# A change to a kernel

A Trainium2 kernel in raw Bass. Each change is traced through the code before it is run; then its result is given, and at the end why.

## The kernel

This version passes the check below. Parts that the changes do not touch are left out, as marked.

~~~python
from contextlib import ExitStack
import numpy as np
import concourse.bass as bass
from concourse import mybir
ALU = mybir.AluOpType
ACT = mybir.ActivationFunctionType
AX = mybir.AxisListType.X
F32 = mybir.dt.float32
BF16 = mybir.dt.bfloat16
U32 = mybir.dt.uint32
I32 = mybir.dt.int32
U8 = mybir.dt.uint8
P = 128
B, S, D = 16, 256, 128
KV = 64
H, DK = 16, 8
TOK = B * S
G = 2
T = G * S
NT = T // P
ITERS = B // G
# ... lines 22 to 28 left out
        self.name, self.sem, self.place, self.total, self.next = name, {}, {}, {}, {}
        for engine, names in steps.items():
# ... lines 31 to 35 left out
    def up(self, engine, step):
        assert self.place[engine, step] == self.next[engine], (self.name, engine, step)
        self.next[engine] = (self.next[engine] + 1) % self.total[engine]
        return self.sem[engine], 1
    def done(self, engine, step, n):
        return self.sem[engine], n * self.total[engine] + self.place[engine, step] + 1
def tile_steps(*names):
    return " ".join(f"{name}{i}" for name in names for i in range(NT))
WEIGHTS = {
# ... lines 45 to 59 left out
COLUMNS = ["ss_b", "gate_b", "fin_b", "l2x_bq", "l2x_bk", "l2x_bv", "l2x_bo", "ret_bq", "ret_bk", "ret_bqs", "ret_bks", "ret_bg0", "ret_bg1", "ret_bo",
# ... lines 61 to 65 left out
    at, out = 0, {}
# ... lines 67 to 73 left out
CH = 3
QG = 2 * CH + 1
TINY = 1e-30
class WeightQuant:
    def __init__(self, ctx, nc, mem, natural, scales):
        self.mem, self.natural, self.scales = mem, natural, scales
        self.sig = Signals(ctx, nc, "weights", dve="max min max_d min_d amax scale inv norm norm_d magic whole",
                           pe="first second", act="copy0 copy1 copy2")
    def dve(self, dve):
        m, sg, nat, sc = self.mem, self.sig, self.natural, self.scales
# ... lines 84 to 104 left out
        m, sg = self.mem, self.sig
# ... lines 106 to 114 left out
        m, sg = self.mem, self.sig
# ... lines 116 to 123 left out
    def __init__(self, ctx, nc, name, buf, clip):
        self.buf, self.clip = buf, clip
        self.sig = Signals(ctx, nc, name, dve="max min amax product scale inv", pool="all", act="sigmoid")
    def act(self, act):
        act.activation(self.buf[:, 3:4], self.clip, ACT.Sigmoid).then_inc(*self.sig.up("act", "sigmoid"))
    def pool(self, pool):
        b = self.buf
        pool.wait_ge(*self.sig.done("dve", "amax", 0))
        pool.partition_all_reduce(b[:, 2:3], b[:, 0:1], P, bass.bass_isa.ReduceOp.max)\
            .then_inc(*self.sig.up("pool", "all"))
    def dve(self, dve, source, negated=False):
        b, sg = self.buf, self.sig
        first, second = source if negated else (source, source)
# ... lines 137 to 156 left out
    def __init__(self, ctx, nc, mem, xscale, wscales):
        self.mem, self.xscale, self.wscales = mem, xscale, wscales
        self.setup = Signals(ctx, nc, "up_setup", dve="scales run negative")
        self.sig = Signals(ctx, nc, "up", pe="p0 p1 p2", act="s0 s1 s2 save",
                           dve="q1 q2 q3 u0 n0 u1 n1 u2 n2")
# ... lines 162 to 174 left out
        m, sg = self.mem, self.sig
# ... lines 176 to 192 left out
        m, sg = self.mem, self.sig
# ... lines 194 to 200 left out
        m, sg = self.mem, self.sig
# ... lines 202 to 209 left out
    def __init__(self, ctx, nc, mem, hscale, wscales):
        self.mem, self.hscale, self.wscales = mem, hscale, wscales
        self.setup = Signals(ctx, nc, "down_setup", dve="scale")
# ... lines 213 to 216 left out
SEG, DIL = 64, 4
SEGS = S // SEG
NEAR = SEG // DIL
PAIRS = 8
EXPERTS = 8
# ... lines 222 to 229 left out
        self.mem, self.probs, self.tri, self.bits = mem, probs, tri, bits
# ... lines 231 to 249 left out
        bank = m.Z[:, 0:n]
# ... lines 251 to 263 left out
        for it in range(BITS):
# ... lines 265 to 281 left out
        before, total, scan, out = (x.rearrange("p (t e) -> p t e", e=EXPERTS) for x in work)
# ... lines 283 to 363 left out
        for it in range(BITS):
# ... lines 365 to 392 left out
class Experts:
    ROW = D + EXPERTS
    BUFFERS = 3
    def __init__(self, ctx, nc, mem, w1, b1, w2, b2, gain, shift, rows, total):
        self.mem, self.w1, self.b1, self.w2, self.b2, self.gain, self.shift = mem, w1, b1, w2, b2, gain, shift
        self.rows, self.total = rows, total
# ... lines 399 to 534 left out
PAD = P + S
class LongKernel:
    def __init__(self, ctx, nc, mem, w, stored):
        self.mem, self.w, self.stored = mem, w, stored
        self.sig = Signals(ctx, nc, "long_kernel", pe="k", act="decay rate env sin",
                           dve="freq arg turns turns2 r1 r2 r3 abs quarter modes prod zero k")
    def act(self, act):
        w, m, sg = self.w, self.mem, self.sig
# ... lines 543 to 549 left out
    def dve(self, dve):
        w, m, sg = self.w, self.mem, self.sig
# ... lines 552 to 555 left out
        dve.tensor_scalar(arg, w["steps"], m.modes[:, 2:3], None, ALU.mult).then_inc(*sg.up("dve", "arg"))
# ... lines 557 to 561 left out
        for i, part in enumerate((TURN, TURN2, TURN3)):
# ... lines 563 to 574 left out
        dve.tensor_copy(m.kernel_pad[:, P:], m.Z[:, 0:S]).then_inc(*sg.up("dve", "k"))
    def pe(self, pe):
        m, sg = self.mem, self.sig
        pe.wait_ge(*sg.done("dve", "prod", 0))
        pe.matmul(m.Z[:, 0:S], m.mode_prod[:, :], m.mode_arg[:, :], start=True, stop=True).then_inc(*sg.up("pe", "k"))
# ... lines 580 to 621 stand in the diff
def weave(ahead, behind, ticks, lag=LAG):
    for _ in range(lag):
        next(ahead)
    done, counts = object(), [lag, 0]
# ... lines 626 to 639 left out
    for rest in (near, far):
        for _ in rest:
            pass
class Clock:
    def __init__(self, ctx, nc, name):
        engines = ("pe", "act", "dve", "pool")
        self.sem = {engine: ctx.enter_context(nc.semaphore(f"{name}_{engine}")) for engine in engines}
        self.total, self.next = dict.fromkeys(engines, 0), dict.fromkeys(engines, 0)
class Section:
    def __init__(self, clock, **steps):
        self.clock, self.place = clock, {}
        for engine, names in steps.items():
            for step in names.split():
                self.place[engine, step] = clock.total[engine]
                clock.total[engine] += 1
    def up(self, engine, step):
        clock = self.clock
        assert self.place[engine, step] == clock.next[engine], (engine, step)
        clock.next[engine] = (clock.next[engine] + 1) % clock.total[engine]
        return clock.sem[engine], 1
    def done(self, engine, step, it):
        return self.clock.sem[engine], it * self.clock.total[engine] + self.place[engine, step] + 1
# ... lines 662 to 664 left out
    for _ in range(ticks):
# ... lines 666 to 672 left out
class LaneNorm:
    def __init__(self, clock, lane, biased=None):
        self.lane, self.biased = lane, biased
        self.sig = Section(clock, dve=tile_steps("stats", "aggr", "scaled"), pool="eps rstd", pe="first_features features",
                           act="first_out out" + " biased" * (biased is not None))
        self.halves = [("first_", slice(0, T // 2), range(0, NT // 2)), ("", slice(T // 2, T), range(NT // 2, NT))]
    def tokens(self, i):
        return self.lane.bank[:, 3, i * P:(i + 1) * P]
    def dve(self, dve, n, z_ready):
        m, sg = self.lane, self.sig
# ... lines 683 to 696 left out
        m, sg = self.lane, self.sig
# ... lines 698 to 703 left out
        m, sg = self.lane, self.sig
        yield
        for (half, _, tiles), bank in zip(self.halves, (0, 1)):
# ... lines 707 to 712 left out
        m, sg = self.lane, self.sig
        out = m.xf[:, :] if out is None else out
        yield
        for (half, cols, _), bank in zip(self.halves, (0, 1)):
# ... lines 717 to 726 left out
class ExpertSum:
    def __init__(self, clock, lane):
        self.lane = lane
        self.sig = Section(clock, pool="xf", pe="z")
        self.loaded = clock.loaded
    def sync(self, sp, source, at):
        rows = bass.AP(source.tensor, at * T * D, [[D, P], [P * D, NT], [1, D]])
        sp.dma_start(self.lane.heads[:, :, :], rows).then_inc(self.loaded, 16)
    def pool(self, pool, x):
        pool.tensor_copy(self.lane.xf[:, :], x).then_inc(*self.sig.up("pool", "xf"))
        yield
    def pe(self, pe, n):
        m, sg = self.lane, self.sig
        pe.wait_ge(*sg.done("pool", "xf", n))
        pe.wait_ge(self.loaded, 16 * n + 16)
# ... lines 742 to 747 left out
    def z_ready(self, n):
        return self.sig.done("pe", "z", n)
class LaneReversal:
    def __init__(self, clock, lane, reverse):
# ... lines 752 to 764 stand in the diff
        self.lane, self.hscale = lane, hscale
        self.sig = Section(clock, pool="x", dve="q1 q2 q3 resid", pe="product z")
    def pool(self, pool, n, x):
        pool.tensor_copy(self.lane.sum, x).then_inc(*self.sig.up("pool", "x"))
        yield from idle(3)
    def dve(self, dve, n, h):
        m, sg = self.lane, self.sig
# ... lines 772 to 774 left out
        dve.wait_ge(*sg.done("pe", "product", n))
# ... lines 776 to 779 left out
        m, sg = self.lane, self.sig
# ... lines 781 to 792 left out
    def z_ready(self, n):
        return self.sig.done("pe", "z", n)
class LaneSegment:
    BLOCK = 2 * SEGS * (DK + 1)
    def __init__(self, clock, lane, w, bq, bv2, bo, neighbours):
        self.lane, self.w, self.bq, self.bv2, self.bo, self.neighbours = lane, w, bq, bv2, bo, neighbours
        self.sig = Section(clock, pe="q k v vd " + each(G, "scores", "peaks", "turned", "out", "back") + " "
                                     + each(G, "dil_scores", "dil_peaks", "dil_turned", "dil_out", "dil_sum") + " z",
                           act="q v0 v1 biased " + each(G, "exp", "copied") + " " + each(G, "dil_exp", "end", "middle"),
                           dve="keys0 keys1 keys2 keys3 dil0 dil1 dil2 dil3 vd0 vd1 "
                               + each(G, "max0_", "max1_", "query0_", "query1_", "recip", "norm") + " "
                               + each(G, "dil_max0_", "dil_max1_", "dil_query0_", "dil_query1_", "dil_recip", "dil_weight",
# ... lines 805 to 813 left out
    def pe(self, pe, n, x_ready):
        m, sg, w = self.lane, self.sig, self.w
        bank = m.bank
# ... lines 817 to 831 left out
        for b in range(G):
# ... lines 833 to 838 left out
            for i in range(2):
                for r in range(4):
                    rows = slice(32 * r, 32 * r + 32)
                    for s in range(2):
                        at = b * S + (2 * i + s) * SEG
# ... lines 844 to 861 left out
            for half in range(2):
                for g in range(SEGS):
                    for c in range(4 * half, 4 * half + 4):
                        at = (b * SEGS + g) * 144 + 18 * c
# ... lines 866 to 919 left out
        m, sg = self.lane, self.sig
        bank = m.bank
# ... lines 922 to 956 left out
    def dve(self, dve, n):
        m, sg = self.lane, self.sig
        bank = m.bank
# ... lines 960 to 976 left out
        for b in range(G):
            dve.wait_ge(*sg.done("pe", f"scores{b}", n))
            for p in range(2):
                at = SPARE_PAIR[2 * p]
# ... lines 981 to 1022 left out
    def z_ready(self, n):
        return self.sig.done("pe", "z", n)
class LaneWide:
    def __init__(self, clock, lane, w, bias):
        self.lane, self.w, self.bias = lane, w, bias
# ... lines 1028 to 1030 left out
        self.sig = Section(clock, pool="ctx qmask kmask",
                           pe="q0 q1 q2 q3 q4 q5 q6 q7 k0 k1 v0 v1 w0 w1 scores0 scores1 "
                              + " ".join(f"first{u} second{u} out{u}" + (f" scores{u + 2}" if u + 2 < NT else "") for u in range(NT)),
                           act="biased q0 q2 q4 q6 v0 v1 w00 w01 exp0 "
                               + " ".join(f"copy0_{u} copy1_{u}" + (f" exp{u + 1}" if u + 1 < NT else "") for u in range(NT)),
                           dve="q1 q3 q5 q7 k00 k01 k10 k11 w10 w11 " + order)
    TICKS = 5 + 2 * NT + 1
    def pool(self, pool, n, words, mask_words, mask_ready):
        m, sg = self.lane, self.sig
# ... lines 1040 to 1046 left out
        m, sg, w = self.lane, self.sig, self.w
        bank = m.bank
# ... lines 1049 to 1057 left out
        for kind, at, first in (("k", 0, 0), ("v", PAIRS * P, 2)):
# ... lines 1059 to 1120 left out
        m, sg = self.lane, self.sig
        bank = m.bank
# ... lines 1123 to 1153 left out
    def dve(self, dve, n):
# ... lines 1155 to 1161 left out
        for half in range(2):
            dve.wait_ge(*sg.done("pe", f"k{half}", n))
            for b in range(G):
                source = bank[:, half, :].rearrange("p (c k) -> p c k", k=P)[:, :, b * KV:(b + 1) * KV]
# ... lines 1166 to 1174 left out
        def spread(x):
# ... lines 1176 to 1200 left out
    def z_ready(self, n):
        return self.sig.done("pe", f"out{NT - 1}", n)
class LaneGate:
    def __init__(self, clock, lane, w):
        self.lane, self.w = lane, w
        self.sig = Section(clock, pe="logits", dve="max sub sum recip prob", act="exp", pool="gates save")
# ... lines 1207 to 1216 left out
    def act(self, act, n):
        m, sg = self.lane, self.sig
        act.wait_ge(*sg.done("dve", "sub", n))
        act.activation(m.gate[:, :], m.gate[:, :], ACT.Exp).then_inc(*sg.up("act", "exp"))
        yield
    def dve(self, dve, n):
        m, sg = self.lane, self.sig
        logits, gate = self.view(m.bank[:, 2, 0:NT * EXPERTS]), self.view(m.gate[:, :])
# ... lines 1225 to 1231 left out
        dve.tensor_reduce(m.gsmall[:, :], gate, AX, ALU.add).then_inc(*sg.up("dve", "sum"))
# ... lines 1233 to 1235 left out
        dve.tensor_tensor(gate, gate, small, ALU.mult).then_inc(*sg.up("dve", "prob"))
    def pool(self, pool, n, x_ready, x_out, gates_out):
# ... lines 1238 to 1241 left out
        pool.tensor_copy(gates_out, m.gate[:, :]).then_inc(*sg.up("pool", "gates"))
        pool.wait_ge(*x_ready)
        m.carry(pool)
        pool.tensor_copy(x_out, m.xf[:, :]).then_inc(*sg.up("pool", "save"))
# ... lines 1246 to 1265 stand in the diff
        pe.wait_ge(*sg.done("dve", "product", n))
# ... lines 1267 to 1274 stand in the diff
        act.activation(m.resid[:, :], m.xf[:, :], ACT.Identity, bias=self.cols["fin"]).then_inc(*sg.up("act", "biased"))
        yield
    def dve(self, dve, n):
        m, sg = self.lane, self.sig
        yield
        dve.wait_ge(*sg.done("act", "ss", n))
        dve.tensor_tensor(m.work[2], m.work[0], m.work[1], ALU.mult).then_inc(*sg.up("dve", "product"))
    def z_ready(self, n):
        return self.sig.done("pe", "z", n)
class LaneCross:
    TICKS = 5 * G + 2
    def __init__(self, clock, lane):
        self.lane = lane
        self.sig = Section(clock, pool="blank", pe="q k v " + each(G, "scores", "peaks", "turned", "out", "back") + " z_tokens z",
                           act="q " + each(G, "exp", "copied") + " af",
                           dve="keys0 keys1 keys2 keys3 " + each(G, "v") + " "
                               + each(G, "max0_", "max1_", "query0_", "query1_", "recip", "norm"))
# ... lines 1292 to 1376 left out
    def pool(self, pool, n, free):
        m = self.lane
        pool.wait_ge(*free)
        m.carry(pool)
        pool.memset(m.peaks_all, 0.0).then_inc(*self.sig.up("pool", "blank"))
        yield from idle(self.TICKS)
    def dve(self, dve, n, key_bias):
# ... lines 1384 to 1397 left out
        for b in range(G):
            dve.wait_ge(*sg.done("pe", f"scores{b}", n))
            for p in range(2):
                at = SPARE_PAIR[2 * p]
# ... lines 1402 to 1411 left out
            heads = bank[:, 1, :].rearrange("p (c w) -> p c w", w=32)[:, :, 0:18].rearrange("p c (j e) -> p c j e", e=DK + 1)
# ... lines 1413 to 1421 left out
    def z_ready(self, n):
        return self.sig.done("pe", "z", n)
class LaneRecurrent:
    TICKS = 4
    def __init__(self, clock, lane, w, cols):
        self.lane, self.w, self.cols = lane, w, cols
        self.sig = Section(clock, pe="f i h z", act="abs_f abs_i exp_f exp_i log_f log_i gate_f gate_i sig_h",
                           dve="min_f min_i sp_f sp_i diff min_h g u input " + each(G, "scan"))
# ... lines 1430 to 1487 left out
    def z_ready(self, n):
        return self.sig.done("pe", "z", n)
class TokenQuant:
    def __init__(self, clock, lane, row):
        self.lane, self.row = lane, row
        self.sig = Section(clock, pe="x product z", act="x",
                           dve="max min amax scale inv norm magic whole " + tile_steps("tok"))
    def dve(self, dve, n, xs_ready):
        m, sg, q = self.lane, self.sig, self.lane.token_scale
        heads = m.heads[:, :, :]
# ... lines 1498 to 1541 left out
    def act(self, act, n):
        m, sg = self.lane, self.sig
        act.wait_ge(*sg.done("pe", "x", n))
        act.activation(m.whole_x[:, :], m.bank[:, 0, :], ACT.Copy).then_inc(*sg.up("act", "x"))
        yield from idle(2)
    def z_ready(self, n):
        return self.sig.done("pe", "z", n)
HV = 2 * DK
# ... lines 1550 to 1750 left out
    def z_ready(self, n):
        return self.sig.done("pe", "z", n)
class SelfLayer:
    ORDER = [(b, j) for b in range(G) for j in (0, 2, 1, 3)]
    TICKS = 1 + 5 * len(ORDER) + 1
    def __init__(self, clock, lane, w, cols):
        self.lane, self.w, self.cols = lane, w, cols
        units = len(self.ORDER)
        self.sig = Section(clock, pe="k q v " + each(units, "scores", "row", "turned", "out", "back") + " z_tokens z",
                           act="k q v " + each(units, "exp", "copied") + " af", pool="blank",
                           dve="keys0 keys2 keys1 keys3 " + each(units, "max", "query", "recip", "norm"))
    def pe(self, pe, n, x_ready, biased_ready):
# ... lines 1763 to 1771 left out
        for k, (b, j) in enumerate(self.ORDER):
# ... lines 1773 to 1799 left out
            for i in range(2):
                for r in range(4):
                    at = ((2 * b + i) * H + 4 * r + j) * (DK + 1)
# ... lines 1803 to 1841 left out
    def pool(self, pool, n, free):
        m = self.lane
        pool.wait_ge(*free)
        m.carry(pool)
        pool.memset(m.peaks_all, 0.0).then_inc(*self.sig.up("pool", "blank"))
        yield from idle(self.TICKS)
# ... lines 1848 to 1875 left out
    def z_ready(self, n):
        return self.sig.done("pe", "z", n)
class FeedForward:
    def __init__(self, clock, lane, w1, b1, w2):
        self.lane, self.w1, self.b1, self.w2 = lane, w1, b1, w2
        self.sig = Section(clock, pe="h0 h1 h2 h3 z", act="g0 g1 g2 g3")
# ... lines 1882 to 1892 left out
    def act(self, act, n):
        m, sg = self.lane, self.sig
        for c in range(FC):
            act.wait_ge(*sg.done("pe", f"h{c}", n))
            act.activation(m.work[c], m.bank[:, c, :], ACT.Gelu, bias=self.b1[:, c:c + 1]).then_inc(*sg.up("act", f"g{c}"))
        yield
    def z_ready(self, n):
        return self.sig.done("pe", "z", n)
class SumLayer:
    def __init__(self, clock, lane):
        self.lane = lane
        self.sig = Section(clock, pe="z")
    def pe(self, pe, n, x_ready, xo_ready):
        m = self.lane
        pe.wait_ge(*x_ready)
        pe.wait_ge(*xo_ready)
        summed(pe, m.bank[:, 3, :], ((m.xf, m.ident), (m.xo, m.ident))).then_inc(*self.sig.up("pe", "z"))
    def z_ready(self, n):
        return self.sig.done("pe", "z", n)
class TernaryLayer:
    TICKS = 6
    def __init__(self, clock, lane, w, scale):
        self.lane, self.w, self.scale = lane, w, scale
        self.sig = Section(clock, pe="up0 up1 up2 up3 a0 a1 a2 a3 b0 b1 b2 b3 z",
                           act="silu0 silu1 silu2 silu3 a0 a1 a2 a3 b0 b1 b2 b3", dve="up0 up1 up2 up3")
# ... lines 1918 to 1970 left out
    def z_ready(self, n):
        return self.sig.done("pe", "z", n)
class Memory:
    pass
def decoder(nc, dram, out):
    with ExitStack() as ctx:
        m = Memory()
        def sb(name, shape, dt=F32):
            return ctx.enter_context(nc.sbuf_tensor(name, shape, dt))
        def sem(name):
            return ctx.enter_context(nc.semaphore(name))
        w = {}
        packs = {}
        for group, parts in WEIGHTS.items():
            at, total = offsets(parts)
# ... lines 1986 to 1991 left out
        col = {name: cols[:, i:i + 1] for i, name in enumerate(COLUMNS)}
# ... lines 1993 to 2006 left out
        weights = sb("weights", [P, 4, 1024])
# ... lines 2008 to 2012 left out
        flat = m.big[:, :, :].rearrange("p c t -> p (c t)")
# ... lines 2014 to 2016 left out
        for group in ("wX", "wY", "wG", "wT"):
# ... lines 2018 to 2020 left out
            spare_columns = packs[group][:, width:] if group == "wY" else None
            packs[group] = packs[group][:, 0:width]
# ... lines 2023 to 2031 stand in the diff
        m.segflat = sb("segvals", [P, G * SEGS * 144 + 16])
        m.dilflat = sb("dilvals", [P, G * P + 16])
        m.whole = sb("whole", [P, QG + CH, P], BF16)
        m.whole_x = sb("whole_x", [P, T], BF16)
        m.whole_h = sb("whole_h", [P, CH, T], BF16)
        m.upscale = sb("upscale", [P, 3 * CH])
        m.downscale = sb("downscale", [P, 1])
        m.hmax = sb("hmax", [P, 2 * CH])
# ... lines 2040 to 2045 stand in the diff
        m.gate = sb("gate", [P, NT * EXPERTS])
        m.gsmall = sb("gsmall", [P, NT])
        gates_all = sb("gates_all", [P, TOK // P * EXPERTS])
# ... lines 2049 to 2064 left out
        m.weighted = [m.heads, m.resid[:, :].rearrange("p (i d) -> p i d", d=D)]
        rows_dram, total_dram = nc.dram_tensor("rows", (TOK, Experts.ROW), F32).ap(), nc.dram_tensor("total", (TOK, D), F32).ap()
        b2 = area[0:EXPERTS, 0:D]
        mode_pack = m.wide_q[0:MODES, 3:5, :].rearrange("p c t -> p (c t)")[:, 0:offsets(MODE_COLUMNS)[1]]
        modes = {name: mode_pack[:, a:a + n] for name, (a, n) in offsets(MODE_COLUMNS)[0].items()}
        m.modes = sb("modes", [MODES, 4])
# ... lines 2071 to 2076 stand in the diff
        m.token_scale = sb("token_scale", [P, 2, NT])
        m.ctxmask = mask_row[:, 0:CTX]
        rows3 = flat[0:3, 9728:11264].bitcast(BF16)
        mask_parts = [rows3[0:1, i * CTX:(i + 1) * CTX] for i in range(3)]
        m.ones3 = m.whole_h[:, 2, 0:P]
        maskbands = flat[:, 9728:10240].bitcast(BF16)
        maskrows = [m.whole_h[:, 2, (i + 1) * P:(i + 1) * P + G * KV].rearrange("p (b k) -> p b k", b=G) for i in range(2)]
# ... lines 2084 to 2090 stand in the diff
        loaded = {name: sem(f"loaded_{name}") for name in [*WEIGHTS, "cols", "x", "ctx", "masks", "modes", "b2", "ctxmask"]}
        stored, mask_moved, saved = sem("stored"), sem("mask_moved"), sem("saved")
        m.carrier = {e: sb(f"carrier_{e}", [P, 8]) for e in ("dve", "pool")}
# ... lines 2094 to 2207 left out
        def halves(lane, start, width, source=None):
            source = lane.smalls if source is None else source
            return lambda i: source[:, start + i % 2 * width:start + (i % 2 + 1) * width]
        for lane in lanes:
            lane.reteps, lane.retvar, lane.retrstd = halves(lane, 64, H), halves(lane, 96, H), halves(lane, 128, H)
            lane.retsquare = halves(lane, 0, 2 * D, lane.work[4])
        const = Signals(ctx, nc, "const", dve="vals0 vals1 ones00 ones01 ones10 ones11 start_bias bv_end bv_mid peaks local_bias dil_bias dil_ones0 dil_ones1",
# ... lines 2215 to 2222 stand in the diff
        xscale = GlobalScale(ctx, nc, "xscale", xbuf, col["clip_x"])
        hscale = GlobalScale(ctx, nc, "hscale", hbuf, col["clip_h"])
        up = QuantUp(ctx, nc, m, xscale, wscales)
        down = QuantDown(ctx, nc, m, hscale, wscales)
# ... lines 2227 to 2238 stand in the diff
            g.gated = GatedConvolution(clock, lane, w, {"ss": col["ss_b"], "gate": col["gate_b"], "fin": col["fin_b"]})
            g.norm.append(LaneNorm(clock, lane, cross_b[0]["o"]))
            g.cross = [LaneCross(clock, lane)]
            g.norm.append(LaneNorm(clock, lane))
            g.quant = TokenQuant(clock, lane, scale_row)
# ... lines 2244 to 2259 left out
        def lane_pool(pool, i, it):
            g, lane = part[i], lanes[i]
            at = bass.ds(it * 2 * T + i * T, T)
            words = bass.ds(it * 2 * G * KV + i * G * KV, G * KV)
            pool.tensor_copy(lane.xf[:, :], m.x_all[:, at]).then_inc(*g.group.up("pool", "xf"))
            for k in range(2):
                pool.tensor_copy(lane.ctxd[:, :, k, :], m.ctx_all[:, words].rearrange("p (b k) -> p b k", k=KV))\
# ... lines 2267 to 2273 stand in the diff
            yield from idle(2)
            yield from g.norm[2].pool(pool, it)
# ... lines 2276 to 2291 left out
        def lane_pe(pe, i, it):
# ... lines 2293 to 2295 left out
            def biased(k):
# ... lines 2297 to 2353 left out
        first = []
# ... lines 2355 to 2469 left out
        def middle(engine, lead, near, far):
# ... lines 2471 to 2494 left out
        def end_act(act, i, it):
            at = bass.ds(it * 2 * T + i * T, T)
# ... lines 2497 to 2509 left out
        def _(sp):
# ... lines 2511 to 2522 left out
            def load_masks(it):
                source = dram["masks"].tensor
# ... lines 2525 to 2527 left out
            def store_rows(it):
# ... lines 2529 to 2533 left out
                sp.dma_start(bass.AP(rows_dram.tensor, it * T * Experts.ROW + D, [[Experts.ROW, P], [P * Experts.ROW, NT], [1, EXPERTS]]),
                             m.gate[:, :].rearrange("p (i e) -> p i e", e=EXPERTS)).then_inc(saved, 16)
# ... lines 2536 to 2541 left out
            sp.dma_start(packs["wE"], dram["wE"]).then_inc(loaded["wE"], 16)
            sp.wait_ge(*far_gate.sig.done("pool", "gates", ITERS - 1))
            sp.dma_start(b2, dram["b2"]).then_inc(loaded["b2"], 16)
            sp.dma_start(packs["wG"], dram["wG"]).then_inc(loaded["wG"], 16)
            sp.dma_start(m.ctxmask, dram["ctxmask"]).then_inc(loaded["ctxmask"], 16)
            sp.wait_ge(experts.added, 16 * NT * EXPERTS)
# ... lines 2548 to 2569 stand in the diff
            sp.wait_ge(stored, 16)
        @block.gpsimd
        def _(pool):
# ... lines 2573 to 2575 left out
            pool.wait_ge(loaded["x"], 16)
            pool.wait_ge(loaded["ctx"], 16)
# ... lines 2578 to 2588 left out
            pool.wait_ge(*const.done("pool", f"seg{G * SEGS - 1}", 0))
            middle(pool, lead_pool, near_pool, far_pool)
            experts.pool(pool, choice.rank.done("dve", "slots", 0), (saved, 16 + 48 * ITERS))
# ... lines 2592 to 2600 stand in the diff
        @block.tensor
        def _(pe):
            pe.wait_ge(loaded["wA"], 16)
# ... lines 2604 to 2607 left out
            for g in first:
                pe.wait_ge(*g.norm[1].sig.done("act", "out", ITERS // 2 - 1))
# ... lines 2610 to 2615 left out
            pe.wait_ge(loaded["wE"], 16)
            pe.wait_ge(loaded["b2"], 16)
            experts.pe(pe)
            with pe.Fori(0, ITERS // 2) as it:
# ... lines 2620 to 2632 stand in the diff
        def _(act):
            act.wait_ge(loaded["cols"], 16)
            act.wait_ge(loaded["modes"], 16)
            long_kernel.act(act)
            with act.Fori(0, ITERS // 2) as it:
# ... lines 2638 to 2642 left out
            with act.Fori(0, ITERS) as it:
                up.act(act, it, m.big[:, :, bass.ds(it * T, T)])
            act.wait_ge(*const.done("pool", f"seg{G * SEGS - 1}", 0))
            middle(act, lead_act, near_act, far_act)
# ... lines 2647 to 2654 stand in the diff
        @block.vector
        def _(dve):
            dve.wait_ge(loaded["cols"], 16)
            dve.wait_ge(loaded["wA"], 16)
            dve.wait_ge(loaded["modes"], 16)
            long_kernel.dve(dve)
            dve.wait_ge(loaded["wX"], 16)
            for i, lane in enumerate(starts):
                dve.memset(lane.vals[:, :, :], 0.0).then_inc(*const.up("dve", f"vals{i}"))
            dve.wait_ge(*const.done("dve", "vals1", 0))
# ... lines 2665 to 2698 left out
            middle(dve, lead_dve, near_dve, far_dve)
            dve.wait_ge(loaded["wD"], 16)
            dve.wait_ge(*far_gate.sig.done("pool", "save", ITERS - 1))
            choice.dve(dve)
            experts.dve(dve)
# ... lines 2704 to 2711 stand in the diff
            dve.wait_ge(loaded["ctxmask"], 16)
            dve.tensor_scalar(m.ctxmask, m.ctxmask, DK ** 0.5, None, ALU.mult).then_inc(*ready_g.up("dve", "mask"))
            for before, part, step, rest in (("mask", mask_parts[0], "high", "rest"),
                                             ("rest", mask_parts[1], "middle", "rest2"),
                                             ("rest2", mask_parts[2], "low", None)):
                dve.wait_ge(*ready_g.done("dve", before, 0))
                dve.tensor_copy(part, m.ctxmask).then_inc(*ready_g.up("dve", step))
                if rest:
                    dve.wait_ge(*ready_g.done("dve", step, 0))
                    dve.tensor_tensor(m.ctxmask, m.ctxmask, part, ALU.subtract).then_inc(*ready_g.up("dve", rest))
            dve.wait_ge(*ready_g.done("dve", "low", 0))
            dve.memset(two.area, 0.0).then_inc(*ready_g.up("dve", "area2"))
            dve.memset(two.state[:, :, :], 0.0).then_inc(*ready_g.up("dve", "state2"))
            dve.memset(one.vals[:, :, :], 0.0).then_inc(*ready_g.up("dve", "vals1"))
            dve.memset(two.vals[:, :, :], 0.0).then_inc(*ready_g.up("dve", "vals2"))
            dve.wait_ge(*ready_g.done("dve", "vals2", 0))
            for i, lane in enumerate(lanes):
                dve.memset(lane.retvals[:, :, :, HV], 1.0).then_inc(*ready_g.up("dve", f"ret_ones{i}"))
                dve.memset(lane.selfvals[:, :, :, DK], 1.0).then_inc(*ready_g.up("dve", f"self_ones{i}"))
            for i, lane in enumerate(lanes):
                for b in range(G):
                    dve.tensor_copy(lane.vals[:, b, 0:144].rearrange("p (c j e) -> p c j e", j=2, e=9)[:, :, :, 8],
                                    m.half2.unsqueeze(1).broadcast_to([P, 8, 2])).then_inc(*ready_g.up("dve", f"val_ones{i}{b}"))
# ... lines 2735 to 2747 stand in the diff
    a = {k: np.asarray(v) for k, v in inputs.items()}
    head = np.arange(P) // DK
    seg = (np.arange(S) // SEG).reshape(2, P).T
    apart = np.abs(seg[:, :, None] - np.arange(SEGS))
    natural = np.zeros((P, (QG + CH) * P), np.float32)
# ... lines 2753 to 2758 left out
    part = {
# ... lines 2760 to 2845 left out
def kernel(**inputs):
# ... lines 2847 to 2850 left out
    dram = {k: nc.dram_tensor("in_" + k, v.shape, mybir.dt.from_np(v.dtype), kind="ExternalInput").ap() for k, v in arrays.items()}
# ... lines 2852 to 2855 left out
~~~

## The check

Each version is built for the chip and then run in the instruction-level simulator with its race detector on. The run must end, and the outputs must be finite and agree with the reference within bounds. A version can fail by a data race, a semaphore race, a deadlock, NaN or inf, wrong values, a read of memory that it has not written, or a refusal by the build. The simulator fills memory that was never written with NaN and refuses most reads of bytes that still belong to an earlier tile.

## Change 1, to the kernel above

~~~diff
--- before.py
+++ after.py
@@ -580,42 +580,61 @@
     def sync(self, sp, dst):
         sp.wait_ge(*self.sig.done("dve", "k", 0))
         sp.dma_start(dst.rearrange("(h l) -> h l", l=PAD), self.mem.kernel_pad[:, :]).then_inc(self.stored, 16)
-CHUNK = 8
-ROUNDS = D // CHUNK // 2
+HALF = 64
+BUFFERS = 4
+LOADS = D // 16
+ROW = 32 * S
 class Convolution:
-    def __init__(self, ctx, nc, mem):
-        self.mem = mem
-        self.toeplitz = [ctx.enter_context(nc.semaphore(f"toeplitz{i}")) for i in range(2)]
-        self.sig = Signals(ctx, nc, "conv", pe="c0 c1", act="out0_0 out0_1 out1_0 out1_1")
-    def sync(self, sp, it, source, i):
-        first = (it * 2 + i) * CHUNK * PAD
-        rows = bass.AP(source.tensor, first + 1, [[1, P], [PAD, CHUNK], [1, S]])
-        sp.dma_start(self.mem.toeplitz[i], rows).then_inc(self.toeplitz[i], 16)
-    def pe(self, pe, it):
-        m = self.mem
-        x = m.x_tok.rearrange("p (b f d) -> p f d b", f=2, d=D)
-        for i in range(2):
-            pe.wait_ge(self.toeplitz[i], it * 16 + 16)
-            out = m.S[i][:, 0, :]
-            for ch in range(CHUNK):
-                col = ch * B
-                h = it * (2 * CHUNK) + (i * CHUNK + ch)
-                x0, x1 = x[:, 0, bass.ds(h, 1), :].rearrange("p a b -> p (a b)"), x[:, 1, bass.ds(h, 1), :].rearrange("p a b -> p (a b)")
-                t = m.toeplitz[i]
-                pe.matmul(out[:, col:col + B], t[:, ch, 0:P], x0, start=True, stop=True)
-                pe.matmul(out[:, 128 + col:128 + col + B], t[:, ch, P:S], x0, start=True, stop=False)
-                mm = pe.matmul(out[:, 128 + col:128 + col + B], t[:, ch, 0:P], x1, start=False, stop=True)
-            mm.then_inc(*self.sig.up("pe", f"c{i}"))
-        pe.wait_ge(*self.sig.done("act", "out1_1", it))
-    def act(self, act, it):
-        m = self.mem
-        out = m.conv_tok.rearrange("p (b f d) -> p f d b", f=2, d=D)
-        for i in range(2):
-            act.wait_ge(*self.sig.done("pe", f"c{i}", it))
-            for f in range(2):
-                h = it * (2 * CHUNK) + i * CHUNK
-                act.activation(out[:, f, bass.ds(h, CHUNK), :], m.S[i][:, 0, f * 128:f * 128 + CHUNK * B]
-                               .rearrange("p (c b) -> p c b", b=B), ACT.Copy).then_inc(*self.sig.up("act", f"out{i}_{f}"))
+    def __init__(self, ctx, nc, mem, kernel, result):
+        self.mem, self.kernel, self.result = mem, kernel, result
+        self.loaded = [ctx.enter_context(nc.semaphore(f"toeplitz{i}")) for i in range(BUFFERS)]
+        self.stored = ctx.enter_context(nc.semaphore("conv_stored"))
+        steps = " ".join(f"out{i}" for i in range(BUFFERS))
+        self.sig = Signals(ctx, nc, "conv", pe=" ".join(f"c{i}" for i in range(BUFFERS)), act=steps, dve=steps)
+    def load(self, sp, n):
+        for hb in range(2):
+            first = (HALF * hb + 8 * n) * PAD + P - HALF + 1
+            rows = bass.AP(self.kernel.tensor, first, [[1, HALF], [PAD, 8], [1, S]])
+            sp.dma_start(self.mem.toeplitz[n % BUFFERS][HALF * hb:HALF * hb + HALF, :, :], rows).then_inc(self.loaded[n % BUFFERS], 16)
+    def store(self, sp, n):
+        sp.wait_ge(*self.sig.done("act", f"out{n % BUFFERS}", n // BUFFERS))
+        sp.wait_ge(*self.sig.done("dve", f"out{n % BUFFERS}", n // BUFFERS))
+        for hb in range(2):
+            rows = bass.AP(self.result.tensor, (HALF * hb + 8 * n) * ROW, [[S, P], [4 * ROW, 2], [1, S]])
+            sp.dma_start(rows, self.mem.conv_rows[n % 2][:, hb, :].rearrange("p (i t) -> p i t", i=2)).then_inc(self.stored, 16)
+    def fetch(self, sp, at, dst, loaded):
+        rows = bass.AP(self.result.tensor, at * T, [[ROW, P], [1, T]])
+        sp.dma_start(dst[:, :], rows).then_inc(loaded, 16)
+    def pe(self, pe, n, bank_free):
+        m, i = self.mem, n % BUFFERS
+        x = m.x_tok.rearrange("p (b j d) -> p j d b", j=4, d=HALF)
+        pe.wait_ge(self.loaded[i], n // BUFFERS * 32 + 32)
+        if n >= BUFFERS:
+            pe.wait_ge(*self.sig.done("act", f"out{i}", n // BUFFERS - 1))
+            pe.wait_ge(*self.sig.done("dve", f"out{i}", n // BUFFERS - 1))
+        elif n == BUFFERS - 1:
+            pe.wait_ge(*bank_free)
+        for idx in range(2):
+            for j in range(4):
+                for c in range(4):
+                    for hb in range(2):
+                        rows = slice(HALF * hb, HALF * hb + HALF)
+                        mm = pe.matmul(m.banks[hb][32 * c:32 * c + B, i, idx * S + HALF * j:(idx + 1) * S],
+                                       x[rows, j, 8 * n + 4 * idx + c, :], m.toeplitz[i][rows, 4 * idx + c, 0:S - HALF * j],
+                                       start=(j == 0), stop=(j == 3))
+        mm.then_inc(*self.sig.up("pe", f"c{i}"))
+    def act(self, act, n):
+        m, i = self.mem, n % BUFFERS
+        act.wait_ge(*self.sig.done("pe", f"c{i}", n // BUFFERS))
+        if n >= 2:
+            act.wait_ge(self.stored, 32 * (n - 1))
+        act.activation(m.conv_rows[n % 2][:, 0, :], m.banks[0][:, i, :], ACT.Copy).then_inc(*self.sig.up("act", f"out{i}"))
+    def dve(self, dve, n):
+        m, i = self.mem, n % BUFFERS
+        dve.wait_ge(*self.sig.done("pe", f"c{i}", n // BUFFERS))
+        if n >= 2:
+            dve.wait_ge(self.stored, 32 * (n - 1))
+        dve.tensor_copy(m.conv_rows[n % 2][:, 1, :], m.banks[1][:, i, :]).then_inc(*self.sig.up("dve", f"out{i}"))
 SPARE = {0: 16, 1: 16, 2: 0, 3: 0}
 SPARE_PAIR = {0: 16, 1: 17, 2: 0, 3: 1}
 LAG = 3
@@ -752,13 +771,19 @@
         self.lane, self.reverse = lane, reverse
         self.sig = Section(clock, pe="turned", act="stored")
     def pe(self, pe, n, xs_ready):
+        m = self.lane
         pe.wait_ge(*xs_ready)
-        pe.matmul(self.lane.bank[:, 2, :], self.reverse, self.lane.xs[:, :, :].rearrange("p t d -> p (t d)"), start=True, stop=True)\
-          .then_inc(*self.sig.up("pe", "turned"))
+        for q in range(2):
+            for hb in range(2):
+                rows = slice(HALF * hb, HALF * hb + HALF)
+                mm = pe.matmul(m.bank[rows, 2, q * NT * HALF:(q + 1) * NT * HALF], self.reverse[:, HALF - HALF * q:P - HALF * q],
+                               m.xs[:, :, rows], start=True, stop=True)
+        mm.then_inc(*self.sig.up("pe", "turned"))
         yield
     def act(self, act, n, tokens):
         act.wait_ge(*self.sig.done("pe", "turned", n))
-        act.activation(tokens, self.lane.bank[:, 2, :], ACT.Copy).then_inc(*self.sig.up("act", "stored"))
+        act.activation(tokens.rearrange("p (e q d) -> p q e d", q=2, d=HALF),
+                       self.lane.bank[:, 2, :].rearrange("p (q e d) -> p q e d", q=2, d=HALF), ACT.Copy).then_inc(*self.sig.up("act", "stored"))
         yield
 class LaneDown:
     def __init__(self, clock, lane, hscale):
@@ -1246,20 +1271,17 @@
 class GatedConvolution:
     def __init__(self, clock, lane, w, cols):
         self.lane, self.w, self.cols = lane, w, cols
-        self.sig = Section(clock, pool="conv", pe="tokens gate ss z", act="af gate ss biased", dve="product")
-    def pool(self, pool, n, conv):
-        m, sg = self.lane, self.sig
-        pool.tensor_copy(m.heads[:, :, :].rearrange("p t d -> p (t d)"), conv).then_inc(*sg.up("pool", "conv"))
+        self.sig = Section(clock, pe="gate ss z", act="gate ss biased", dve="product")
+        self.loaded = clock.loaded
+    def sync(self, sp, conv, at):
+        conv.fetch(sp, at, self.lane.af, self.loaded)
+    def pool(self, pool):
         yield
     def pe(self, pe, n, x_ready):
         m, sg, w = self.lane, self.sig, self.w
         pe.wait_ge(*x_ready)
-        pe.wait_ge(*sg.done("pool", "conv", n))
-        for i in range(NT):
-            mm = pe.transpose(m.bank[:, 0, i * P:(i + 1) * P], m.heads[:, i, :], m.ident)
-        mm.then_inc(*sg.up("pe", "tokens"))
         pe.matmul(m.bank[:, 1, :], w["gate"], m.xf[:, :], start=True, stop=True).then_inc(*sg.up("pe", "gate"))
-        pe.wait_ge(*sg.done("act", "af", n))
+        pe.wait_ge(self.loaded, 16 * n + 16)
         pe.matmul(m.bank[:, 2, :], w["ss"], m.af[:, :], start=True, stop=True).then_inc(*sg.up("pe", "ss"))
         yield
         pe.wait_ge(*sg.done("act", "biased", n))
@@ -1267,8 +1289,6 @@
         summed(pe, m.bank[:, 3, :], ((m.resid, m.ident), (m.work[2], w["fin"]))).then_inc(*sg.up("pe", "z"))
     def act(self, act, n):
         m, sg = self.lane, self.sig
-        act.wait_ge(*sg.done("pe", "tokens", n))
-        act.activation(m.af[:, :], m.bank[:, 0, :], ACT.Copy).then_inc(*sg.up("act", "af"))
         for j, part in ((1, "gate"), (0, "ss")):
             act.wait_ge(*sg.done("pe", part, n))
             act.activation(m.work[j], m.bank[:, 2 - j, :], ACT.Gelu, bias=self.cols[part]).then_inc(*sg.up("act", part))
@@ -2023,9 +2043,7 @@
             if group == "wY":
                 biases = spare_columns[:, 0:4 + 4 * SEG]
         w["fc1"], w["fc2"] = flat[:, 0:4096], flat[:, 4096:8192]
-        m.x_tok = flat[:, 8192:12288]
-        m.conv_tok = flat[:, 0:4096]
-        m.toeplitz = [flat[:, 4096 + i * 2048:6144 + i * 2048].rearrange("p (c t) -> p c t", t=S) for i in range(2)]
+        m.x_tok = flat[:, 0:TOK]
         m.wide_q = sb("wide_area", [P, PAIRS, T])
         area = sb("value_area", [P, 2048])
         m.wide_o = area[:, :].rearrange("p (b c k) -> p b c k", b=G, c=PAIRS)
@@ -2040,6 +2058,10 @@
         xbuf, hbuf = sb("xscale", [P, 6]), sb("hscale", [P, 6])
         wscales = sb("wscales", [P, 2, QG + 1])
         spread = sb("spread", [P, 4096])
+        both_weights = weights[:, :, :].rearrange("p a c -> p (a c)")
+        m.toeplitz = [x.rearrange("p (c t) -> p c t", t=S) for x in
+                      (both_weights[:, 0:2048], both_weights[:, 2048:4096], m.keys[:, :, :].rearrange("p b c -> p (b c)"), spread[:, 0:2048])]
+        m.conv_rows = [m.wide_q[:, 2 * i:2 * i + 2, :] for i in range(2)]
         m.kmask_g = sb("kmask_g", [2, G * KV], BF16)
         mask_row = spread[0:1, 2816:2816 + (TOK + CTX) // 4]
         bv2 = sb("bv2", [P, 2])
@@ -2071,6 +2093,7 @@
         m.mode_arg, m.mode_turns = m.wide_q[0:MODES, 0, 0:S], m.wide_q[0:MODES, 0, S:2 * S]
         m.mode_env, m.mode_prod = m.wide_q[0:MODES, 1, 0:S], m.wide_q[0:MODES, 1, S:S + D]
         m.kernel_pad = m.wide_q[:, 2, 0:PAD]
+        conv_dram = nc.dram_tensor("conv", (D * ROW,), F32).ap()
         kernel_dram = nc.dram_tensor("long_kernel", (D * PAD,), F32).ap()
         m.rotary = w["rotary"].rearrange("p (i t) -> p i t", i=4)
         m.state = flat[:, 11264:11264 + G * P].rearrange("p (b c) -> p b c", b=G)
@@ -2084,7 +2107,7 @@
         m.minus_half = sb("minus_half", [P, NT])
         m.eps4 = sb("eps4", [P, NT])
         key_bias = sb("key_bias", [P, 2, 4])
-        scale_row, diagonal, all_ones = flat[:, 12096:12224], m.wide_q[:, 0, 0:P], m.wide_q[:, 0, P:2 * P]
+        scale_row, diagonal, all_ones = flat[:, 12096:12224], m.wide_q[:, 4, 0:P], m.wide_q[:, 4, P:2 * P]
         m.banks = [ctx.enter_context(nc.psum_tensor(f"banks{i}", [P, 4, 512], F32)) for i in range(2)]
         m.S = [m.banks[0][:, 2 * i:2 * i + 2, :] for i in range(2)]
         m.PT, m.O, m.Z = m.banks[1][:, 0:2, :], m.banks[1][:, 2, :], m.banks[1][:, 3, :]
@@ -2215,8 +2238,8 @@
                         pool="minus_half eps4 segs qones kones " + " ".join(f"seg{g}" for g in range(G * SEGS)))
         kernel_stored = sem("kernel_stored")
         ready_g = Signals(ctx, nc, "ready_g", pe="row",
-                          dve="area state ones3 blank mask high rest middle rest2 low area2 state2 vals1 vals2 ret_ones0 self_ones0 ret_ones1 "
-                              "self_ones1 val_ones00 val_ones01 val_ones10 val_ones11 keys2 keys3 w3 diagonal all_ones row")
+                          dve="diagonal all_ones area state ones3 blank mask high rest middle rest2 low area2 state2 vals1 vals2 ret_ones0 self_ones0 ret_ones1 "
+                              "self_ones1 val_ones00 val_ones01 val_ones10 val_ones11 keys2 keys3 row w3")
         masks_loaded = sem("masks_loaded")
         NG = 9
         quant = WeightQuant(ctx, nc, m, w["natural"], wscales)
@@ -2227,12 +2250,13 @@
         long_kernel = LongKernel(ctx, nc, m, modes, kernel_stored)
         choice = Choice(ctx, nc, m, gates_all, w["tri"], w["bits"], w["iota"], w["token"], w["block"])
         experts = Experts(ctx, nc, m, w["fc1"], w["b1"], w["fc2"], b2, col["ln_w"], col["ln_b"], rows_dram, total_dram)
-        conv = Convolution(ctx, nc, m)
+        conv = Convolution(ctx, nc, m, kernel_dram, conv_dram)
         cross_w = [{k: w[f"{c}{k}"] for k in "qkvo"} for c in ("l2x_w", "c_")]
         cross_b = [{k: col[f"{c}{k}"] for k in "qkvo"} for c in ("l2x_b", "c_b")]
         part = []
         for i, lane in enumerate(lanes):
             g, clock = Memory(), Clock(ctx, nc, f"lane{i}")
+            clock.loaded = sem(f"lane{i}_loaded")
             part.append(g)
             g.norm = []
             g.group = Section(clock, pool="xf ctx0 ctx1 mask maskcol")
@@ -2267,7 +2291,7 @@
                     .then_inc(*g.group.up("pool", f"ctx{k}"))
             pool.tensor_copy(lane.maskrow.rearrange("p b k -> p (b k)"), maskbands[:, words]).then_inc(*g.group.up("pool", "mask"))
             pool.tensor_copy(lane.maskcol, w["maskcol"][:, bass.ds(it * 2 * G + i * G, G)]).then_inc(*g.group.up("pool", "maskcol"))
-            yield from g.gated.pool(pool, it, m.conv_tok[:, at])
+            yield from g.gated.pool(pool)
             yield from g.norm[0].pool(pool, it)
             yield from g.cross[0].pool(pool, it, g.norm[0].sig.done("act", "out", it))
             yield from g.norm[1].pool(pool, it)
@@ -2548,22 +2572,31 @@
             for i, g in enumerate(ends):
                 g.sum.sync(sp, total_dram, i)
             sp.wait_ge(kernel_stored, 16)
-            for i in range(2):
-                conv.sync(sp, 0, kernel_dram, i)
-            with sp.Fori(1, ITERS // 2) as it:
+            conv.load(sp, 0)
+            conv.load(sp, 1)
+            for it in range(1, ITERS // 2):
                 for i, g in enumerate(ends):
                     sp.wait_ge(*g.sum.z_ready(it - 1))
                     g.sum.sync(sp, total_dram, it * 2 + i)
-            with sp.Fori(1, ROUNDS) as it:
-                for i in range(2):
-                    sp.wait_ge(*conv.sig.done("pe", f"c{i}", it - 1))
-                    conv.sync(sp, it, kernel_dram, i)
-            sp.wait_ge(*conv.sig.done("act", "out1_1", ROUNDS - 1))
+                if it + 1 < BUFFERS:
+                    conv.load(sp, it + 1)
             sp.dma_start(packs["wT"], dram["wT"]).then_inc(loaded["wT"], 16)
             sp.wait_ge(*ready_g.done("dve", "low", 0))
             for i in range(1, 12):
                 row = 32 * (i // 3) + i % 3
                 sp.dma_start(maskbands[row:row + 1, :], mask_parts[i % 3]).then_inc(mask_moved, 16)
+            for n in range(LOADS):
+                if n + BUFFERS < LOADS:
+                    sp.wait_ge(*conv.sig.done("pe", f"c{n % BUFFERS}", n // BUFFERS))
+                    conv.load(sp, n + BUFFERS)
+                conv.store(sp, n)
+            sp.wait_ge(conv.stored, 32 * LOADS)
+            for i, g in enumerate(part):
+                g.gated.sync(sp, conv, i)
+            with sp.Fori(1, ITERS // 2) as it:
+                for i, g in enumerate(part):
+                    sp.wait_ge(*g.attention.z_ready(it - 1))
+                    g.gated.sync(sp, conv, it * 2 + i)
             for g in part:
                 sp.wait_ge(*g.norm[NG - 1].sig.done("act", "out", ITERS // 2 - 1))
             sp.dma_start(out, m.x_all[:, :]).then_inc(stored, 16)
@@ -2592,9 +2625,8 @@
             pool.wait_ge(experts.added, 16 * NT * EXPERTS)
             with pool.Fori(0, ITERS // 2) as it:
                 weave(end_pool(pool, 0, it), end_pool(pool, 1, it), end_ticks, 1)
-            pool.wait_ge(*conv.sig.done("act", "out1_1", ROUNDS - 1))
             pool.wait_ge(mask_moved, 16 * 11)
-            pool.wait_ge(*ready_g.done("dve", "row", 0))
+            pool.wait_ge(*ready_g.done("dve", "w3", 0))
             m.carry(pool)
             with pool.Fori(0, ITERS // 2) as it:
                 weave(lane_pool(pool, 0, it), lane_pool(pool, 1, it), ticks)
@@ -2620,13 +2652,15 @@
                 weave(end_pe(pe, 0, it), end_pe(pe, 1, it), end_ticks, 1)
             for g in ends:
                 pe.wait_ge(*g.turn.sig.done("act", "stored", ITERS // 2 - 1))
-            with pe.Fori(0, ROUNDS) as it:
-                conv.pe(pe, it)
+            pe.wait_ge(*ready_g.done("dve", "all_ones", 0))
+            pe.matmul(m.Z[:, 0:P], all_ones, diagonal, start=True, stop=True).then_inc(*ready_g.up("pe", "row"))
+            for n in range(LOADS):
+                conv.pe(pe, n, ready_g.done("dve", "row", 0))
+            for engine in ("act", "dve"):
+                pe.wait_ge(*conv.sig.done(engine, f"out{BUFFERS - 1}", LOADS // BUFFERS - 1))
             pe.wait_ge(loaded["wG"], 16)
             pe.wait_ge(loaded["wT"], 16)
-            pe.wait_ge(*ready_g.done("dve", "all_ones", 0))
-            pe.matmul(m.Z[:, 0:P], all_ones, diagonal, start=True, stop=True).then_inc(*ready_g.up("pe", "row"))
-            pe.wait_ge(*ready_g.done("dve", "row", 0))
+            pe.wait_ge(*ready_g.done("dve", "w3", 0))
             with pe.Fori(0, ITERS // 2) as it:
                 weave(lane_pe(pe, 0, it), lane_pe(pe, 1, it), ticks)
         @block.scalar
@@ -2647,8 +2681,8 @@
             experts.act(act)
             with act.Fori(0, ITERS // 2) as it:
                 weave(end_act(act, 0, it), end_act(act, 1, it), end_ticks, 1)
-            with act.Fori(0, ROUNDS) as it:
-                conv.act(act, it)
+            for n in range(LOADS):
+                conv.act(act, n)
             act.wait_ge(loaded["wG"], 16)
             with act.Fori(0, ITERS // 2) as it:
                 weave(lane_act(act, 0, it), lane_act(act, 1, it), ticks)
@@ -2704,8 +2738,9 @@
             with dve.Fori(0, ITERS // 2) as it:
                 weave(end_dve(dve, 0, it), end_dve(dve, 1, it), end_ticks, 1)
             dve.wait_ge(loaded["wG"], 16)
+            dve.tensor_scalar(diagonal, m.ident, wscales[:, 0, 2 * CH:QG], None, ALU.mult).then_inc(*ready_g.up("dve", "diagonal"))
+            dve.memset(all_ones, 1.0).then_inc(*ready_g.up("dve", "all_ones"))
             dve.memset(one.area, 0.0).then_inc(*ready_g.up("dve", "area"))
-            dve.wait_ge(*conv.sig.done("act", "out1_1", ROUNDS - 1))
             dve.memset(m.state[:, :, :], 0.0).then_inc(*ready_g.up("dve", "state"))
             dve.memset(m.ones3, 1.0).then_inc(*ready_g.up("dve", "ones3"))
             dve.memset(maskbands, 0.0).then_inc(*ready_g.up("dve", "blank"))
@@ -2735,13 +2770,13 @@
             for i, name in enumerate(("l2x_bk", "c_bk")):
                 dve.scalar_tensor_tensor(out=key_bias[:, i, :], in0=w["head4"], scalar=col[name], in1=w["pair_spare4"],
                                          op0=ALU.mult, op1=ALU.subtract).then_inc(*ready_g.up("dve", f"keys{2 + i}"))
+            dve.wait_ge(*ready_g.done("pe", "row", 0))
+            dve.tensor_copy(scale_row, m.Z[:, 0:P]).then_inc(*ready_g.up("dve", "row"))
+            for n in range(LOADS):
+                conv.dve(dve, n)
             dve.wait_ge(loaded["wT"], 16)
             w3 = w["w3"].rearrange("p (c d) -> p c d", d=D)
             dve.tensor_tensor(w3, w3, w["w3_row"].unsqueeze(1).broadcast_to([P, FC, D]), ALU.mult).then_inc(*ready_g.up("dve", "w3"))
-            dve.tensor_scalar(diagonal, m.ident, wscales[:, 0, 2 * CH:QG], None, ALU.mult).then_inc(*ready_g.up("dve", "diagonal"))
-            dve.memset(all_ones, 1.0).then_inc(*ready_g.up("dve", "all_ones"))
-            dve.wait_ge(*ready_g.done("pe", "row", 0))
-            dve.tensor_copy(scale_row, m.Z[:, 0:P]).then_inc(*ready_g.up("dve", "row"))
             with dve.Fori(0, ITERS // 2) as it:
                 weave(lane_dve(dve, 0, it), lane_dve(dve, 1, it), ticks)
 def pack(inputs):
~~~

### Trace

1. The hunks, in order.
   - `Convolution` is rewritten: four Toeplitz buffers `m.toeplitz[n % 4]` with semaphores `toeplitz0..3`, one new semaphore `conv_stored`, two row buffers `m.conv_rows[n % 2]`, all eight banks, and DRAM `conv`.
   - `LaneReversal` makes four matmuls into bank 2, with a rearranged copy out.
   - `GatedConvolution` loses its pool copy and transpose, and takes `m.af` from a DMA on `clock.loaded`.
   - `x_tok` moves to `flat[:, 0:4096]`; Toeplitz buffers lie in `weights`, `keys` and `spread[:, 0:2048]`; `conv_rows` is `wide_q[:, 0:4]`; `diagonal` and `all_ones` move to `wide_q[:, 4]`.
   - The order of `ready_g` changes, and the loops of sp, pool, pe, act and dve change with it.

2. Toeplitz indexing. `first = (HALF*hb + 8*n)*PAD + P - HALF + 1`, with PAD 384. Partition p, time t reads padded index 65+p+t, at most 65+63+255 = 383, the last of the row. That is kernel[t-(63-p)], so partition p must hold token 64j+63-p. Does the reversal store that? For q=0 the slice `reverse[:, 64:128]` gives k = 63-m, for q=1 `reverse[:, 0:64]` gives k = 127-m, if `reverse` is the anti-diagonal its name and old use imply. The copy puts (e,q,d) at 128e+64q+d, equal to `(b j d)` at 256b+64j+d. The channel is 64hb+8n+4idx+c, at most 127 for n=7. Indexing agrees.

3. Convolution matmuls. The stationary slice is [64,16], the moving slice [64,256-64j], the output [16,256-64j] at partition 32c, columns idx*256+64j onward. Do the start flags clear a live sum? `start=(j == 0)` clears one bank by one 32-partition quadrant, per the Trainium skill's PSUM page. idx=0 runs all four j before idx=1 starts, and each c has its own quadrant. Row tiles 0 and 64 write `m.banks[0]` and `m.banks[1]`, never one bank together. Partitions 32c+16..31 are read by the evacuation though convolution does not write them; the lanes filled those banks earlier, and the values go to unused batch rows 16..31 in DRAM. Sums hold.

4. Store and fetch addresses. Partition 32c+b of half i goes to (64hb+8n)*ROW + (32c+b)*256 + 4*ROW*i. With ROW = 8192 that is row 64hb+8n+4i+c, batch b. `fetch` reads row h, columns at*512, with at up to 7, ending at 4096. The shapes [128,2,256] agree on both sides of the store.

5. Load semaphores. Each load posts 2×16 on `loaded[n % BUFFERS]`, and pe waits `n // BUFFERS * 32 + 32`. For n=0 that is 32, for n=4 it is 64. Load 4 is issued only after `c0` of trip 0, by which time pe has already seen 32. No two loads share a semaphore in flight, so this wait has a single meaning.

6. Store semaphore. Is the same true of `conv_stored`? `store(sp, n)` waits for `out{n % 4}` from act and dve, then issues two DMAs, each `.then_inc(self.stored, 16)`. It never waits for the preceding store. Act trip 2 has `act.wait_ge(self.stored, 32 * (n - 1))`, that is 32, meant to say store 0 has left `conv_rows[0]`. Before that wait act has finished out0 and out1. Dve likewise waits only at its n=2, so out1 exists on both engines with no store complete. Sp can therefore pass `c0`, issue load 4 and store 0, pass `c1`, issue load 5 and store 1, while store 0 is moving. Four DMAs of 16 then stand against a wait for 32.

7. Does anything make store 0's two increments arrive first? All four come from sp, but the Trainium skill's DMA page says completion is not FIFO per issuing engine, and warns that two DMAs in flight on one semaphore can fill each other's count. The value 32 can be one half of store 0 and one half of store 1. Act then overwrites `conv_rows[0][:, 0, :]` while store 0 may be reading it. A middle trip, n=5, waits 128 = stores 0..3, while store 4 may already be issued after out4: the same ambiguity. The last trip, n=7, waits 192 = stores 0..5 while store 6 may be in flight. Only sp's final `32 * LOADS` = 256 is a total and unambiguous. The suspicion stands for every n from 2 on, for both act and dve.

8. `ready_g` order and progress. Code order is diagonal, all_ones, area, state and so on through keys2, keys3, row, w3, matching the new string. Pe sends the row matmul after `all_ones`; dve copies `scale_row`, then starts convolution; pe trip 3, the one that uses Z's bank, waits for `row`. Sp's `low` wait precedes the stores, and dve reaches `low` without convolution. Loads 2 and 3 are issued at it=1 and it=2. Trip 4 of pe needs load 4, which needs only `c0`. No cycle appears.

9. Moved memory. `end_act` fills x_tok over fc1 only after `total` has been fetched, which follows `experts.added`. `maskbands` (from 9728), `state` (11264) and `scale_row` (12096) lie beyond 4096, so dropping their convolution waits is consistent. Where `packs["wG"]`, `packs["wT"]`, `two.area` and lane `work` lie is left out. The new act `gate` write to `m.work[1]` can precede completion of the last stores from `wide_q[:, 0:4]`; whether they share bytes is not printed.

10. Fetch on `clock.loaded`. Each lane has its own semaphore and one DMA in flight; the next waits for `attention.z_ready(it-1)`, after pe has passed 16n+16. The first fetch follows the full 256 on `conv_stored`. This new read closes, in contrast with step 6.

11. Weighing. The arithmetic, flags and cross-engine progress hold. The firm fault is the single `conv_stored` semaphore, shared by stores 0 and 1 (and each later pair) while intermediate thresholds guard reuse of two buffers. The ambiguity is in the wait itself, whose count increments from different unordered DMAs can meet, so a semaphore-race report is expected ahead of the data race on `conv_rows` that it permits. The remaining doubt is whether the detector treats DMAs of one issuing queue as ordered.

Verdict before the run: it fails with a semaphore race (chance of passing: 24 in 100).

### Result

The version failed with a semaphore race.

~~~text
SemaphoreRace: DVE (I-9373) waits for semaphore $163 conv_stored >= 32, which can be met by SP (I-168) (incremented it to 16), SP (I-169) (incremented it to 32) and also by SP (I-175) (incremented it to 48), SP (I-176) (incremented it to 64): on hardware the wait may pass after either.
~~~

## Trying a fix

Steps 6 and 7 found this fault: DVE's `conv_stored` wait for 32 counts SP I-168 and I-169, yet I-175 and I-176 may fill it. A repair needs one semaphore per `conv_rows` buffer; act, dve and the final sp wait must follow.

~~~diff
--- before.py
+++ after.py
@@ -589,5 +589,5 @@
         self.mem, self.kernel, self.result = mem, kernel, result
         self.loaded = [ctx.enter_context(nc.semaphore(f"toeplitz{i}")) for i in range(BUFFERS)]
-        self.stored = ctx.enter_context(nc.semaphore("conv_stored"))
+        self.stored = [ctx.enter_context(nc.semaphore(f"conv_stored{i}")) for i in range(2)]
         steps = " ".join(f"out{i}" for i in range(BUFFERS))
         self.sig = Signals(ctx, nc, "conv", pe=" ".join(f"c{i}" for i in range(BUFFERS)), act=steps, dve=steps)
@@ -602,5 +602,5 @@
         for hb in range(2):
             rows = bass.AP(self.result.tensor, (HALF * hb + 8 * n) * ROW, [[S, P], [4 * ROW, 2], [1, S]])
-            sp.dma_start(rows, self.mem.conv_rows[n % 2][:, hb, :].rearrange("p (i t) -> p i t", i=2)).then_inc(self.stored, 16)
+            sp.dma_start(rows, self.mem.conv_rows[n % 2][:, hb, :].rearrange("p (i t) -> p i t", i=2)).then_inc(self.stored[n % 2], 16)
     def fetch(self, sp, at, dst, loaded):
         rows = bass.AP(self.result.tensor, at * T, [[ROW, P], [1, T]])
@@ -628,5 +628,5 @@
         act.wait_ge(*self.sig.done("pe", f"c{i}", n // BUFFERS))
         if n >= 2:
-            act.wait_ge(self.stored, 32 * (n - 1))
+            act.wait_ge(self.stored[n % 2], n // 2 * 32)
         act.activation(m.conv_rows[n % 2][:, 0, :], m.banks[0][:, i, :], ACT.Copy).then_inc(*self.sig.up("act", f"out{i}"))
     def dve(self, dve, n):
@@ -634,5 +634,5 @@
         dve.wait_ge(*self.sig.done("pe", f"c{i}", n // BUFFERS))
         if n >= 2:
-            dve.wait_ge(self.stored, 32 * (n - 1))
+            dve.wait_ge(self.stored[n % 2], n // 2 * 32)
         dve.tensor_copy(m.conv_rows[n % 2][:, 1, :], m.banks[1][:, i, :]).then_inc(*self.sig.up("dve", f"out{i}"))
 SPARE = {0: 16, 1: 16, 2: 0, 3: 0}
@@ -2591,5 +2591,6 @@
                     conv.load(sp, n + BUFFERS)
                 conv.store(sp, n)
-            sp.wait_ge(conv.stored, 32 * LOADS)
+            for finished in conv.stored:
+                sp.wait_ge(finished, 16 * LOADS)
             for i, g in enumerate(part):
                 g.gated.sync(sp, conv, i)
~~~

Store n now follows `out` n on both engines, hence both waits for store n-2 on its semaphore, so no uncounted increment can meet those waits. Each semaphore ends at 4 stores times 32, the 128 that sp awaits. One more semaphore is taken. The larger risk is a hidden fault at left-out placements: early lane writes against the last stores, or the `m.af` fetch. Chance of passing: 77 in 100.

The patched version failed with a data race.

~~~text
RaceCondition: Single-core race (core 0)
WRITE(wide_area) without proper synchronization with prior op READ(wide_area) that updates conv_stored0 to 128, but this WRITE only waited on conv_stored0 >= 96. The prior op is SDMA packets on HWDGE queue of SP (qSPDynamicHW) engines 0,1,2,3,4,5,6,7,8,9,10,11,12,13,14,15 (#103 on engine 0).
Prior Instruction I-202 :  SP DMACopy out=[dt.float32@conv_set+917504:[[256, 128], [32768, 2], [1, 256]]] in=[dt.float32@wide_area_set+512:[[4096, 128], [256, 2], [1, 256]]] queue=qSPDynamicHW mode=Copy oob_is_err=True cce_op=AluOpType.bypass single_packet=False ant_dge_precooked=True  update:S[conv_stored0]+=16
[cut]
~~~

### A second try, on top of the first

The `conv_stored` semaphore race is gone; a fault it hid shows, one that step 9 left open. I-202 reads `wide_area` at 512 for `conv` offset 917504 = (64 + 8*6)*8192: second half of store 6, from `conv_rows[0]`. Its semaphore ends at 128. The unnamed writer (the message is cut) waited only for 96, the act and dve wait at n=6. Nothing after that makes pool, act or dve wait for stores 6 and 7; only sp does. Likely a lane tile shares `wide_q[:, 0:4]`. A repair must order every lane write after both final counts. As lane tiles are left out, each engine that writes SBUF gets the wait before its lane loop; this covers `conv_rows[1]` and store 7 too.

~~~diff
--- before.py
+++ after.py
@@ -2629,4 +2629,6 @@
             pool.wait_ge(mask_moved, 16 * 11)
             pool.wait_ge(*ready_g.done("dve", "w3", 0))
+            for finished in conv.stored:
+                pool.wait_ge(finished, 16 * LOADS)
             m.carry(pool)
             with pool.Fori(0, ITERS // 2) as it:
@@ -2685,4 +2687,6 @@
             for n in range(LOADS):
                 conv.act(act, n)
+            for finished in conv.stored:
+                act.wait_ge(finished, 16 * LOADS)
             act.wait_ge(loaded["wG"], 16)
             with act.Fori(0, ITERS // 2) as it:
@@ -2776,4 +2780,6 @@
             for n in range(LOADS):
                 conv.dve(dve, n)
+            for finished in conv.stored:
+                dve.wait_ge(finished, 16 * LOADS)
             dve.wait_ge(loaded["wT"], 16)
             w3 = w["w3"].rearrange("p (c d) -> p c d", d=D)
~~~

Every pool, act and dve write of the lanes now follows 128 on both semaphores, so stores 6 and 7 have finished reading `wide_q`. No cycle arises: the stores need only the convolution steps, which act and dve issue before the new waits, and pool takes no part in them. What remains is a fault in left-out lane code, such as reuse of `m.af` by the next trip's fetch, and wrong values from the new layout. Chance of passing: 77 in 100.

The patched version passed the check.

The run confirms both faults gone, though not on a chip. The patch likely over-orders: it guesses at left-out tiles, tests no wait alone, and gives up overlap of the last stores with lane work outside `wide_q`. "must order every lane write" holds only for writes to those bytes. "Nothing after that" is false: act's `ss` follows pe's `self.loaded` wait, hence sp's totals. "need only the convolution steps" omits sp's `low` wait. "Every pool, act and dve write of the lanes" holds for the lane loops; dve's setup writes, such as those to `lane.retvals`, come before the new waits. In the first try, "A repair needs one semaphore per `conv_rows` buffer" is too strict: sp could instead wait for each store before it issues the next.

## Why change 1 failed

The rule comes from the check's message, and the Trainium skill's DMA page agrees: two DMAs in flight on one semaphore can fill each other's count. An increment outside a wait's count is safe when ordered after that wait, or after the increments it counted. With one semaphore per row buffer it is, since each store needs both engines' `out` step, and that follows their waits for the store before it on that buffer.

The second rule: a wait does not cover a store issued after those it counts, so waits made for reusing a buffer inside the loop never cover its last store. An engine's next write to that memory must be ordered after that last store, as here by its own wait for the final count or through another engine. On a chip a late store could likewise send out overwritten rows (not run).

Before the change neither case arose: the old convolution made no result stores, its results stayed in `conv_tok`, and pool waited for `out1_1` and `row` before the lanes.

The trace in hindsight. Steps 6 and 7 decided the first failure; n=2, n=5 and n=7 give 32, 128 and 192 as stated.

Step 6, "Dve likewise waits only at its n=2": dve waits on `conv_stored` at every n from 2 to 7; n=2 is the first. Step 8, "load 4, which needs only `c0`": sp must also first pass its `low` wait and the `z_ready` waits before it. Step 8, "the one that uses Z's bank": trip 7 uses that bank too, after trip 3. Step 9, "The new act `gate` write": the write is unchanged; the change only removed the `tokens` wait and the `af` copy before it.

The first result settles the doubt in step 11: the detector does not treat these SP DMAs as ordered. Step 9 raised the second fault as a doubt, and step 11 left it out of the weighing. The second run shows a write to `wide_area` that is not ordered after the last use of `conv_rows[0]`; whether it is the `gate` write to `m.work[1]` is not shown. In the patched version pool, act and dve wait for the stores before their lane loops. Step 2 assumed `reverse` anti-diagonal, and step 10 assumed where `attention` stands.

To carry over. When a change guards a rotation of DMA buffers with one completion semaphore, list which DMAs can be in flight at each intermediate wait and check that only the intended ones can make up its count. Then check that whatever takes the buffers' memory after the loop is ordered after the last DMAs too.
